# A change to a kernel

A Trainium2 kernel in raw Bass. Each change is traced through the code before it is run; then its result is given, and at the end why.

## The inputs

From the reference program:

~~~python
kernel_name = 'mk_seq_preln_d1_jaxref_r8_1cd66c'
~~~

The reference program's inputs, by name, type and shape:

~~~text
L0_attn_x: float32 [16, 256, 128]
L0_attn_Wq: float32 [8, 128, 128]
L0_attn_bq: float32 [8, 128]
L0_attn_Wk: float32 [8, 128, 128]
L0_attn_bk: float32 [8, 128]
L0_attn_Wv: float32 [8, 128, 128]
L0_attn_bv: float32 [8, 128]
L0_attn_Wo: float32 [8, 128, 128]
L0_attn_bo: float32 [8, 128]
L0_attn_g1: float32 [8, 128]
L0_attn_be1: float32 [8, 128]
L0_attn_g2: float32 [8, 128]
L0_attn_be2: float32 [8, 128]
L0_attn_W1: float32 [8, 128, 512]
L0_attn_c1: float32 [8, 512]
L0_attn_W2: float32 [8, 512, 128]
L0_attn_c2: float32 [8, 128]
L0_attn_gf: float32 [128]
L0_attn_bef: float32 [128]
L0_ffn_gamma: float32 [128]
L0_ffn_beta: float32 [128]
L0_ffn_router_w: float32 [8, 128]
L0_ffn_W1: float32 [8, 128, 512]
L0_ffn_W2: float32 [8, 512, 128]
~~~

## The kernel

This version passes the check below. Parts that the changes do not touch are left out, as marked.

~~~python
from contextlib import ExitStack
import numpy as np
import concourse.bass as bass
from concourse import mybir
F32 = mybir.dt.float32
F32R = mybir.dt.float32r
ALU = mybir.AluOpType
ACT = mybir.ActivationFunctionType
AX = mybir.AxisListType
P = 128
LAYERS = 8
EXPERTS = 8
HEADS, HEAD = 16, 8
FF = 4
HALVES = 8
T = 4
N = T * P
# ... lines 18 to 24 left out
KVW = P + HEADS
VW = P + 2
C_GIN, C_BIN = 0, 8
C_G1, C_B1 = 16, 24
C_BQ = 32
C_C1 = 40
C_GAMMA, C_BETA = 72, 73
C_END = 74
GROUPS = ((0, 1, 2), (3,))
PAIR_TOKENS = 2 * N
GROUP_OF = {p: g for g, ps_ in enumerate(GROUPS) for p in ps_}
REGION = [PAIR_TOKENS * len(ps_) for ps_ in GROUPS]
BLOCKS = [2 * PAIR_TOKENS * len(ps_) // P + EXPERTS - 1 for ps_ in GROUPS]
GROUP_ROWS = [EXPERTS * REGION[g] + (EXPERTS - 1) * P for g in range(len(GROUPS))]
GROUP_BASE = [sum(GROUP_ROWS[:g]) for g in range(len(GROUPS))]
XROWS = sum(GROUP_ROWS)
XW = P + 2
TOKENS = HALVES * N
# ... lines 43 to 50 stand in the diff
        for ps_ in GROUPS for i in range(len(ps_))]
STAGE = [SURE[p] if p in [ps_[0] for ps_ in GROUPS] else SURE[p] - SURE[p - 1] for p in range(PAIRS)]
FIRST = [sum(STAGE[:p]) for p in range(PAIRS)]
N_BLOCKS = sum(STAGE)
SECOND_GROUP = FIRST[GROUPS[1][0]]
EARLY = 2 * len(GROUPS[0])
STAGE_OF = [p for p in range(PAIRS) for _ in range(STAGE[p])]
BIG = 1e30
RSQRT_START = float(0x5f3759df)
ROWS = 8
R_GIN, R_BIN, R_BO = 0, 1, 2
R_G1, R_B1, R_C2 = 3, 4, 5
R_BK = 6
def wait(eng, sem, count):
    if not isinstance(count, int) or count > 0:
        eng.wait_ge(sem, count)
def wait_apart(eng, sem, count, passed):
    wait(eng, sem, count)
    if not isinstance(count, int):
        eng.sem_inc(passed, 1)
def upto(l, s, h, per=1, base=0):
    return l * (HALVES * per) + per * (2 * s + h + 1 + base)
# ... lines 73 to 98 left out
def build(nc, x, rows, cols, wqkv, wo, w1, w2, router, out):
    ctx = ExitStack()
    with ctx:
        def sb(name, shape, dt=F32):
            return ctx.enter_context(nc.sbuf_tensor(name, shape, dt))
        def sem(name):
            return ctx.enter_context(nc.semaphore(name))
        bank = [ctx.enter_context(nc.psum_tensor("ps01", [P, 2, 512], F32)),
                ctx.enter_context(nc.psum_tensor("ps23", [P, 2, 512], F32)),
                ctx.enter_context(nc.psum_tensor("ps45", [P, 2, 512], F32)),
                ctx.enter_context(nc.psum_tensor("ps67", [P, 2, 512], F32))]
        def ps(b):
            return bank[b // 2][:, b % 2, :]
        x_all = sb("x_all", [P, HALVES, T, P])
# ... lines 113 to 115 left out
        ident = sb("ident", [P, P])
# ... lines 117 to 184 left out
        xn_t = [sb(f"xn_t{k}", [P, N]) for k in range(2)]
# ... lines 186 to 200 left out
        earlier = sb("earlier", [P, P], BF16)
# ... lines 202 to 264 left out
        s2_done, stat2_done, mv2_done, x2_done, xt_lo_done = (sem(n) for n in ("s2_done", "stat2_done", "mv2_done", "x2_done", "xt_lo_done"))
# ... lines 266 to 268 left out
        offset_done, mv0_done, std0_done, outer_done, bef_in = (
            sem(n) for n in ("offset_done", "mv0_done", "std0_done", "outer_done", "bef_in"))
        p_step, mvg_done, std_done, fin_ready = (sem(n) for n in ("p_step", "mvg_done", "std_done", "fin_ready"))
        xn_done, xrow_done, fin_scaled = sem("xn_done"), sem("xrow_done"), sem("fin_scaled")
        ft_mm, xnt_done = sem("ft_mm"), sem("xnt_done")
        r_prep, rb_mm, rb_done, r_mm, r_sub, r_ex, r_step = (
            sem(n) for n in ("r_prep", "rb_mm", "rb_done", "r_mm", "r_sub", "r_ex", "r_step"))
        member_done, count_done, rank_mm, over_done, slot_done, table_done = (
            sem(n) for n in ("member_done", "count_done", "rank_mm", "over_done", "slot_done", "table_done"))
        filled, w2_all_in = sem("filled"), sem("w2_all_in")
        sent = [sem(f"sent{k}") for k in range(XROW)]
        block_in = [sem(f"block_in{k}") for k in range(RING)]
        xf_mm, x_t_done, up_mm, up_done, down_mm, y_done = (
            sem(n) for n in ("xf_mm", "x_t_done", "up_mm", "up_done", "down_mm", "y_done"))
        y_sent = [sem(f"y_sent{k}") for k in range(YB)]
        y_in = [sem(f"y_in{k}") for k in range(1 + HALVES - EARLY)]
        y_added, z_done = sem("y_added"), sem("z_done")
        def first_norm(u):
            return hid[u % 2][:, u // 2, :].rearrange("p (t n) -> p t n", t=T)
        LAST = LAYERS - 1
# ... lines 289 to 295 stand in the diff
        block = ctx.enter_context(nc.Block())
        @block.sync
        def _(sp):
            def load_raw(l):
                if not isinstance(l, int) or l > 0:
                    wait_apart(sp, qkv_split, l * 8, sp_passed)
                    wait_apart(sp, w1_scaled, l * 8, sp_passed)
                    wait_apart(sp, bias_mm, l * 8, sp_passed)
                sp.dma_start(raw_qkv[:, :], wqkv[bass.ds(l, 1)].rearrange("l p n -> (l p) n")).then_inc(raw_in, 16)
                sp.dma_start(raw_w1[:, :], w1[bass.ds(l, 1)].rearrange("l p n -> (l p) n")).then_inc(raw_in, 16)
            def set_qkv(l):
                wait_apart(sp, qkv_split, l * 8 + 8, sp_passed)
                wait_apart(sp, kvp_mm, upto(l, -1, 1), sp_passed)
                sp.dma_start(this_qkv[:, :, :].bitcast(F32), next_qkv[:, :, :].bitcast(F32)).then_inc(qkv_in, 16)
            def set_wo(l):
                if l < LAST:
                    wait_apart(sp, wo_mm, upto(l, -1, 1), sp_passed)
# ... lines 313 to 330 left out
            sp.dma_start(x_all[:, 0], x[0]).then_inc(x_in[0], 16)
            sp.dma_start(col[:, :], cols).then_inc(col_in, 16)
            load_raw(0)
            sp.dma_start(x_all[:, 1], x[1]).then_inc(x_in[1], 16)
            load_rows(0, 0)
            for u in range(2, HALVES):
                sp.dma_start(x_all[:, u], x[u]).then_inc(x_in[u], 16)
# ... lines 338 to 379 left out
            def load_weights(b):
# ... lines 381 to 385 left out
                elif 2 <= b < 6:
                    sp.wait_ge(outer_done, b - 1)
# ... lines 388 to 393 left out
            def load_block(b):
                p = STAGE_OF[b]
                at = b - FIRST[p]
                if at == 0:
                    for ahead in range(LEAD):
                        load_weights(b + ahead)
                    for k in range(XROW):
                        wait(sp, sent[k], 16 * 2 * T * times(k, XROW, 2 * (p + 1)))
                if b >= RING:
                    sp.wait_ge(y_done, b - RING + 1)
                sp.dma_start(xblk[b % RING][:, :], xs[bass.ds(starts.pop(b), P), :]).then_inc(block_in[b % RING], 16)
                if at + LEAD < STAGE[p]:
                    load_weights(b + LEAD)
            def load_results(u):
                if u in (0, EARLY):
                    last = SECOND_GROUP if u == 0 else N_BLOCKS
                    for k in range(YB):
                        sp.wait_ge(y_sent[k], 16 * times(k, YB, last))
                if u == 0:
                    sp.wait_ge(kvp_mm, upto(LAST, 3, 1))
                for k in two:
                    sp.dma_start(loaded(u, k),
                                 ys[k * TOKENS + u * N:k * TOKENS + u * N + N].rearrange("(t p) n -> p t n", p=P)
                                 ).then_inc(y_in[max(u - EARLY + 1, 0)], 16)
            def store(u):
                sp.wait_ge(y_added, u + 1)
# ... lines 420 to 428 stand in the diff
                load_results(u)
            for u in range(EARLY - 2, HALVES):
                store(u)
            sp.wait_ge(out_done, 16 * HALVES)
        @block.gpsimd
        def _(pool):
            g = nc.gpsimd
            g.memset(ident[:, :], 0.0).then_inc(const_step, 1)
            g.memset(mask[:, :], 1.0).then_inc(const_step, 1)
            g.memset(order[:, :], 1.0).then_inc(const_step, 1)
            g.memset(ones[:, :], 1.0).then_inc(const_step, 1)
            g.memset(neg_half[:, :], -0.5).then_inc(const_step, 1)
            for h in two:
                g.memset(v[h][:, :, P:VW], 1.0).then_inc(const_step, 1)
            pool.wait_ge(const_step, 7)
            g.affine_select(out=ident[:, :], in_=ident[:, :], compare_op=ALU.not_equal, fill=1.0, base=0,
                            pattern=[[-1, P]], channel_multiplier=1).then_inc(const_step, 1)
# ... lines 446 to 544 left out
            def resid_f(l, s, h):
                lw = layer_at(l, s) % 2
                wait_apart(pool, x1_done, upto(l, s, h), pool_passed)
                wait_apart(pool, s2_done, upto(l, s - 1, h), pool_passed)
# ... lines 549 to 593 left out
            def offset_input(u):
# ... lines 595 to 597 left out
                g.tensor_tensor(x_all[:, u], x_all[:, u], bef[:, :].unsqueeze(1).to_broadcast([P, T, P]),
# ... lines 599 to 608 left out
            def sum_inv(p):
                pool.wait_ge(mvg_done, 2 * p + 2)
                g.tensor_scalar(g_neg[p][:, :], f_mv[1][p][:, :, 0], -1.0, 0.0, ALU.mult, ALU.add)
                link(g.tensor_scalar(n_var[p][:, :], f_mv[1][p][:, :, 1], 1.0 + EPS, EPS * EPS, ALU.mult, ALU.add))
                link(g.tensor_tensor(n_std[p][:, :], n_var[p][:, :], half8[:, :], ALU.pow))
                g.tensor_tensor(n_shift[p][:, :], n_std[p][:, :], g_neg[p][:, :], ALU.mult).then_inc(std_done, 1)
            def slot(l, ring, s, first, last):
# ... lines 616 to 639 left out
                if p2:
                    inv_std2(l, s - 2, 0)
                    scale_resid(l, s - 2, 0)
                    if last and s == 3:
                        sum_inv(0)
# ... lines 645 to 692 left out
            for b in range(N_BLOCKS):
                send_block(b)
                for p, first, per in ((2, THIRD, THIRDS), (3, FOURTH, FOURTHS)):
# ... lines 696 to 699 left out
        def _(act):
# ... lines 701 to 719 left out
            def split_x1(l, s, h):
                wait(act, t1_mm, upto(l, s, h))
                wait(act, w1_mm, upto(l, s - 1, h, per=FF))
                a.activation(x1_hi[h][:, :], ps(7 if h == 0 else 0), ACT.Copy).then_inc(x1_hi_done, 1)
# ... lines 724 to 728 left out
                    if c == 0:
                        wait(act, w2_mm, upto(l, s - 1, h))
                    wait_apart(act, w1_mm, upto(l, s, h, per=FF) - (FF - 1 - c), act_passed)
                    a.activation(hid[h][:, c, :], ps(3 + h + c), ACT.Gelu,
                                 bias=col[:, bass.ds(lw * FF + (C_C1 + c), 1)]).then_inc(hid_done, 1)
            def copy_att(l, s, h):
                wait(act, attt_mm, upto(l, s, h))
                wait(act, wo_mm, upto(l, s - 1, h))
                a.activation(att_t[h][:, :], ps(2 * h), ACT.Copy).then_inc(attt_sb, 1)
            def split_xt(l, s, h):
                wait(act, t2_mm, flipped_upto(l, s, h))
                wait(act, kvp_mm, upto(l, s, h))
                a.activation(xt_hi[:, half_at(l, s, h)], ps(4 + h), ACT.Copy).then_inc(xt_hi_done, 1)
            def scale_rows(i, src, dst, tile_sem):
                for t in range(T):
                    ins = a.activation(dst[:, t, :], src[:, t, :], ACT.Identity, bias=shift[i][:, t:t + 1],
                                       scale=rstd[i][:, t:t + 1])
                ins.then_inc(tile_sem, 1)
# ... lines 747 to 753 stand in the diff
            def norm2(l, s, h):
                wait(act, rstd2_done, upto(l, s, h, base=8))
                scale_rows(2 + h, s2[h], s2[h], x2_done)
            def last_norm2(s, h):
                act.wait_ge(rstd2_done, upto(LAST, s, h, base=8))
                for t in range(T):
                    at = h * T + t
                    ins = a.activation(s2[h][:, t, :], s2[h][:, t, :], ACT.Identity, bias=g_shift[s][:, at:at + 1],
                                       scale=g_std[s][:, at:at + 1])
                ins.then_inc(x2_done, 1)
            def start(u):
                act.wait_ge(rstd2_done, u + 1)
                scale_rows(2 + u, x_all[:, u], first_norm(u), x2_done)
            def start_split(u):
                wait(act, t2_mm, u + 1)
                a.activation(xt_hi[:, u], ps(START_BANK[u]), ACT.Copy).then_inc(xt_hi_done, 1)
            act.wait_ge(raw_in, 32)
            a.activation(this_qkv[:, 0, :], raw_qkv[:, :], ACT.Copy).then_inc(qkv_split, 4)
# ... lines 772 to 777 left out
            def slot(l, s, first, last):
# ... lines 779 to 788 left out
                if last and s == 3:
                    feature_rows(0)
                    feature_rows(1)
# ... lines 792 to 811 left out
                flips = p2 and not final(l, s - 2)
                if flips:
# ... lines 814 to 817 left out
                if flips:
# ... lines 819 to 822 left out
            def token_tiles(u, tiles):
                p, at = u // 2, (u % 2) * T
                act.wait_ge(std_done, p + 1)
                if u >= XROW:
                    act.wait_ge(sent[u % XROW], 16 * 2 * T * (u // XROW))
                for t in tiles:
                    a.activation(xrow[u % XROW][:, 0, t, 0:P], x_all[:, u, t, :], ACT.Identity,
                                 bias=n_shift[p][:, at + t:at + t + 1], scale=n_std[p][:, at + t:at + t + 1]
                                 ).then_inc(xn_done, 1)
            def token_copy(u):
                act.wait_ge(xn_done, (u + 1) * T)
                a.activation(xrow[u % XROW][:, 1, :, 0:P], xrow[u % XROW][:, 0, :, 0:P], ACT.Copy).then_inc(xrow_done, 1)
            def token_rows(u):
                token_tiles(u, range(T))
                token_copy(u)
            def keep_sum(u):
                p, at = u // 2, (u % 2) * T
                act.wait_ge(fin_ready, p + 1)
                for t in range(T):
                    ins = a.activation(x_all[:, u, t, :], x_all[:, u, t, :], ACT.Identity,
# ... lines 843 to 862 left out
            token_rows(1)
            norm1(LAST, 3, 0)
            norm1(LAST, 3, 1)
            split_x1(LAST, 3, 0)
            split_x1(LAST, 3, 1)
            gelu(LAST, 3, 0)
            gelu(LAST, 3, 1)
            feature_rows(2)
            feature_rows(3)
            token_rows(2)
            exponentials(1)
            token_rows(3)
            block_features(0)
            block_features(1)
            for b in range(N_BLOCKS):
                silu(b)
                if b + 2 < N_BLOCKS:
# ... lines 880 to 910 stand in the diff
        @block.vector
        def _(dve):
            d = nc.vector
            stats = [0]
            def moments(i, src, stats, mvs, count):
                for t in range(T):
                    ins = d.bn_stats(stat[i][:, t, :], src[:, t, :])
                ins.then_inc(stats, 1)
                wait_apart(dve, stats, count, dve_passed)
                for t in range(T):
                    ins = d.bn_aggr(mv[i][:, t, :], stat[i][:, t, :])
                ins.then_inc(mvs, 1)
            def keys_values(l, s, h):
                ring = layer_at(l, s) % 2
                wait(dve, kvp_mm, upto(l, s, h))
                wait(dve, kvm_mm, upto(l, s - 1, h))
                for half in two:
# ... lines 928 to 955 left out
            def attend(l, s, h):
                wait(dve, att_mm, upto(l, s, h))
                wait(dve, attt_mm, upto(l, s - 1, h))
                src = bank[h][:, :, 0:2 * KVW].rearrange("p b (t n) -> p b t n", t=2)
# ... lines 960 to 987 left out
            def add_res2(l, s, h):
                wait(dve, w2_mm, upto(l, s, h))
                wait(dve, resf_done, upto(l, s, h))
                if l * SLOTS + s > 0 and not final(l, s - 1):
                    wait(dve, t2_mm, flipped_upto(l, s - 1, h))
                if l == LAST and s == 3:
                    dve.wait_ge(z_done, h + 1)
                else:
                    wait(dve, resa_mul, upto(l, s - 1, h))
                d.tensor_tensor(s2[h][:, :, :], ps(down_bank(l, s, h)).rearrange("p (t n) -> p t n", t=T),
                                res_f[h][:, :, :], ALU.add).then_inc(s2_done, 1)
            def moments2(l, s, h):
                wait(dve, s2_done, upto(l, s, h))
                wait(dve, rstd2_done, upto(l, s - 1, h, base=8))
                moments(2 + h, s2[h], stat2_done, mv2_done, upto(l, s, h, base=8))
# ... lines 1003 to 1020 left out
            def start(u):
                dve.wait_ge(x_in[u], 16)
                moments(2 + u, x_all[:, u], stat2_done, mv2_done, u + 1)
# ... lines 1024 to 1075 left out
            def sum_inv(p):
                dve.wait_ge(mvg_done, 2 * p + 2)
                d.tensor_scalar(g_neg[p][:, :], f_mv[1][p][:, :, 0], -1.0, None, ALU.mult)
                link(d.tensor_scalar(n_var[p][:, :], f_mv[1][p][:, :, 1], 1.0 + EPS, EPS * EPS, ALU.mult, ALU.add))
                rsqrt(n_std[p][:, :], n_var[p][:, :])
                d.tensor_tensor(n_shift[p][:, :], n_std[p][:, :], g_neg[p][:, :], ALU.mult).then_inc(std_done, 1)
# ... lines 1082 to 1086 left out
            def outer_residual(u):
                p, at = u // 2, (u % 2) * T
                if u < 4:
                    dve.wait_ge(std0_done, u + 1)
                dve.wait_ge(offset_done, u + 1)
                dve.wait_ge(last_in, 80)
                for t in range(T):
                    ins = d.scalar_tensor_tensor(out=res_a[:, u, t, :], in0=res_a[:, u, t, :],
                                                 scalar=f_mv[0][p][:, at + t, 0:1],
                                                 in1=end_g1[:, 0, :], op0=ALU.subtract, op1=ALU.mult)
                link(ins)
                for t in range(T):
                    ins = d.scalar_tensor_tensor(out=x_all[:, u, t, :], in0=res_a[:, u, t, :],
                                                 scalar=f_std[p][:, at + t:at + t + 1],
                                                 in1=x_all[:, u, t, :], op0=ALU.mult, op1=ALU.add)
                ins.then_inc(outer_done, 1)
            def sum_moments(u):
                dve.wait_ge(outer_done, u + 1)
                half_moments(1, u, x_all, mvg_done)
            def slot(l, ring, s, first, last):
                p1, p2 = not first or s >= 1, not first or s >= 2
                flips = p2 and not final(l, s - 2)
# ... lines 1109 to 1119 left out
                if p2:
                    add_res2(l, s - 2, 1)
# ... lines 1122 to 1125 left out
                if p2:
                    moments2(l, s - 2, 0)
# ... lines 1128 to 1137 left out
                if last and s == 3:
                    sum_moments(1)
                    moments2(l, s - 2, 1)
                    logits(0)
                    first_choice(0)
                    second_choice(0)
                    add_res2(l, s - 1, 0)
# ... lines 1145 to 1156 left out
                if p2:
                    moments2(l, s - 2, 1)
# ... lines 1159 to 1166 left out
                if flips:
                    lo_xt(l, s - 2, 0)
                if p1:
                    add_res2(l, s - 1, 0)
# ... lines 1171 to 1176 left out
                if last and s == 2:
                    outer_residual(0)
                if flips:
                    lo_xt(l, s - 2, 1)
                if last and s == 2:
                    outer_residual(1)
            def last_ffn_residual(h):
                dve.wait_ge(x1_done, upto(LAST, 3, h))
                dve.wait_ge(s2_done, upto(LAST, 2, h))
                g1, b1 = (row[:, LAST % 2, kind:kind + 1, :].to_broadcast([P, T, P]) for kind in (R_G1, R_B1))
                link(d.tensor_tensor(res_f[h][:, :, :], s1[h][:, :, :], g1, ALU.mult))
                d.tensor_tensor(res_f[h][:, :, :], res_f[h][:, :, :], b1, ALU.add).then_inc(resf_done, 1)
            def last_residual(u):
                dve.wait_ge(x2_done, upto(LAST, u // 2, u % 2, base=8))
                link(d.tensor_tensor(res_a[:, u], s2[u % 2][:, :, :], end_gin.to_broadcast([P, T, P]), ALU.mult))
                d.tensor_tensor(res_a[:, u], res_a[:, u], end_bin.to_broadcast([P, T, P]), ALU.add).then_inc(z_done, 1)
                dve.wait_ge(z_done, u - T + 1)
            def over_experts(x):
                return x.unsqueeze(2).to_broadcast([P, 2 * T, EXPERTS])
            def logits(p):
                k = p % 2
                dve.wait_ge(std_done, p + 1)
                if p == 0:
                    dve.wait_ge(rb_done, 1)
                link(d.tensor_tensor(offset[k][:, :, :], over_experts(n_shift[p][:, :]),
                                     r_bias[:, 1:2, :].to_broadcast([P, 2 * T, EXPERTS]), ALU.mult))
                link(d.tensor_tensor(offset[k][:, :, :], offset[k][:, :, :],
                                     r_bias[:, 0:1, :].to_broadcast([P, 2 * T, EXPERTS]), ALU.add))
                dve.wait_ge(r_mm, p + 1)
                link(d.tensor_tensor(raw[:, :, :], ps(1)[:, 0:2 * T * EXPERTS].rearrange("p (t e) -> p t e", t=2 * T),
                                     over_experts(n_std[p][:, :]), ALU.mult))
                link(d.tensor_tensor(raw[:, :, :], raw[:, :, :], offset[k][:, :, :], ALU.add))
                link(d.tensor_reduce(mx[:, :], raw[:, :, :], AX.X, ALU.max))
                link(d.tensor_tensor(rel[:, :, 0:EXPERTS], raw[:, :, :], over_experts(mx[:, :]), ALU.subtract))
# ... lines 1211 to 1216 left out
            def routing(p):
                first_choice(p)
                second_choice(p)
            def first_choice(p):
                if p == 0:
                    dve.wait_ge(const_done, 2)
                choose(rel[:, :, 0:EXPERTS], 0)
                link(d.scalar_tensor_tensor(out=rest[:, :, :], in0=best[:, 0, :, :], scalar=-BIG,
                                            in1=rel[:, :, 0:EXPERTS], op0=ALU.mult, op1=ALU.add))
                d.tensor_reduce(rel[:, :, EXPERTS], rest[:, :, :], AX.X, ALU.max).then_inc(r_sub, 1)
            def second_choice(p):
                dve.wait_ge(r_sub, p + 1)
                link(d.tensor_tensor(rest[:, :, :], rest[:, :, :], over_experts(rel[:, :, EXPERTS]), ALU.subtract))
                choose(rest[:, :, :], 1)
                d.tensor_tensor(member[:, :, :], best[:, 0, :, :], best[:, 1, :, :], ALU.add).then_inc(member_done, 1)
                dve.wait_ge(member_done, p + 1)
                link(d.tensor_reduce(counted[p][:, :], member[:, :, :].rearrange("p t e -> p e t"), AX.X, ALU.add))
                if p not in [ps_[0] for ps_ in GROUPS]:
                    link(d.tensor_tensor(counted[p][:, :], counted[p][:, :], counted[p - 1][:, :], ALU.add))
                d.tensor_copy(counted_bf[p][:, :], counted[p][:, :]).then_inc(count_done, 1)
            def slots(p):
# ... lines 1238 to 1240 left out
                rank = ps(1)[:, 2 * T * EXPERTS:4 * T * EXPERTS].rearrange("p (t e) -> p t e", t=2 * T)
                link(d.tensor_tensor(place[:, :, :], rank,
# ... lines 1243 to 1266 left out
            def table(p):
# ... lines 1268 to 1308 left out
            def add_results(u):
                dve.wait_ge(y_in[max(u - EARLY + 1, 0)], 32 * (EARLY if u < EARLY else 1))
                dve.wait_ge(fin_scaled, u + 1)
                link(d.tensor_tensor(x_all[:, u], x_all[:, u], loaded(u, 0), ALU.add))
                d.tensor_tensor(x_all[:, u], x_all[:, u], loaded(u, 1), ALU.add).then_inc(y_added, 1)
            for l in range(LAYERS):
                for s in range(SLOTS):
                    slot(l, l % 2, s, l == 0, l == LAST)
            lo_x1(LAST, 3, 0)
            add_res2(LAST, 2, 1)
            lo_x1(LAST, 3, 1)
            outer_residual(2)
            outer_residual(3)
            sum_moments(2)
            sum_moments(3)
            sum_inv(1)
            table(0)
            moments2(LAST, 2, 0)
            logits(1)
            routing(1)
            slots(1)
# ... lines 1330 to 1396 stand in the diff
                elif b >= N_BLOCKS - 3:
                    add_results(b - N_BLOCKS + 3)
            for u in range(3, HALVES):
                add_results(u)
        @block.tensor
        def _(pe):
            t_ = nc.tensor
            def three(out_, a_hi, a_lo, b_hi, b_lo):
                t_.matmul(out_, a_hi, b_hi, start=True, stop=False)
                t_.matmul(out_, a_hi, b_lo, start=False, stop=False)
                return t_.matmul(out_, a_lo, b_hi, start=False, stop=True)
            def project(l, s, h, first, last):
                u, of = half_at(l, s, h), layer_at(l, s)
                qkv = next_qkv if of == LAST else this_qkv
                if begins_layer(l, s) and h == 0:
                    if first or of == LAST:
                        pe.wait_ge(qkv_split, of * 8 + 8)
# ... lines 1414 to 1416 left out
                if h == 1:
                    wait(pe, s2_done, upto(l, s - 2, 0))
# ... lines 1419 to 1430 left out
            def key_value(l, s, h):
                wait(pe, k_done, upto(l, s, h))
                wait(pe, v_done, upto(l, s, h))
                for q in two:
                    for t in two:
                        ins = t_.matmul(ps(1 + h)[:, q * 256:q * 256 + P + 1], kt[h][:, 2 * q + t, :],
                                        v[h][:, 2 * q + t, 0:P + 1], start=t == 0, stop=t == 1)
                ins.then_inc(kvm_mm, 1)
            def attention(l, s, h, first):
                wait(pe, kv_done, upto(l, s, h))
                wait(pe, qt_done, upto(l, s, h))
                if h == 0:
                    wait(pe, x1_lo_done, upto(l, s - 1, 1))
                else:
                    wait(pe, hid_done, upto(l, s - 1, 0, per=FF) - 3)
                for t in range(T):
                    ins = t_.matmul(bank[h][:, t // 2, (t % 2) * KVW:(t % 2 + 1) * KVW], qt[h][:, t * P:(t + 1) * P],
                                    kv[h][:, t // 2, :], start=True, stop=True)
                ins.then_inc(att_mm, 1)
            def flip(b, src):
                for t in range(T):
                    ins = t_.transpose(ps(b)[:, t * P:(t + 1) * P], src[:, t, :], ident[:, :])
                return ins
            def flips(u):
# ... lines 1455 to 1467 stand in the diff
            def out_proj(l, s, h):
                of = layer_at(l, s)
                o = last_wo if of == LAST else this_wo
                if begins_layer(l, s) and h == 0:
                    pe.wait_ge(last_in if of == LAST else wo_in, 80 if of == LAST else of * 16 + 16)
                wait(pe, attt_sb, upto(l, s, h))
                wait(pe, hid_done, upto(l, s - 1, 1, per=FF) - h)
                for t in range(T):
                    ins = t_.matmul(ps(7 - h)[:, t * P:(t + 1) * P], att_t[h][:, t * P:(t + 1) * P], o[:, :],
                                    start=True, stop=True)
                ins.then_inc(wo_mm, 1)
            def flip_x1(l, s, h, tail=False):
                wait(pe, x1_done, upto(l, s, h))
                if h == 1 and not tail:
                    wait(pe, qt_done, upto(l, s + 1, 0))
                flip(7 if h == 0 else 0, s1[h]).then_inc(t1_mm, 1)
            def ff_up(l, s, h, between=None):
# ... lines 1485 to 1492 left out
                for c in range(FF):
                    chunk = slice(c * P, (c + 1) * P)
                    if h == 0 and c == 3:
                        wait(pe, s2_done, upto(l, s - 1, 1))
                    if h == 1 and c < 3:
                        wait(pe, hid_done, upto(l, s, 0, per=FF) - 2 + c)
                    if l == LAST and s == 2 and h == 0 and 1 <= c < 3:
                        pe.wait_ge(xnt_done, c)
# ... lines 1501 to 1504 left out
            def ff_down(l, s, h, between=None):
# ... lines 1506 to 1512 left out
                for t in range(T):
                    for c in range(FF):
                        ins = t_.matmul(ps(down_bank(l, s, h))[:, t * P:(t + 1) * P], hid[h][:, c, t * P:(t + 1) * P],
# ... lines 1516 to 1519 left out
            def flip_x2(l, s, h):
                wait(pe, x2_done, upto(l, s, h, base=8))
                wait(pe, hid_done, upto(l, s + 1, 1, per=FF) - 3 + h)
                flip(4 + h, s2[h]).then_inc(t2_mm, 1)
            def bias_products(l):
# ... lines 1525 to 1529 left out
                t_.matmul(b[:, 0:2 * P], boff[:, :], raw_qkv[:, P:QKV], start=True, stop=True)
                t_.matmul(b[:, 256:257], raw_qkv[:, 0:P], col[:, bass.ds(l + C_BIN, 1)], start=True, stop=True)
                for c in range(FF):
                    ins = t_.matmul(b[:, 260 + c:261 + c], raw_w1[:, c * P:(c + 1) * P], col[:, bass.ds(l + C_B1, 1)],
                                    start=True, stop=True)
                ins.then_inc(bias_mm, 8)
            def router_bias():
                pe.wait_ge(r_prep, 2)
                t_.matmul(ps(1)[:, 0:EXPERTS], boff[:, :], r_raw[:, :], start=True, stop=True)
                t_.matmul(ps(1)[:, EXPERTS:2 * EXPERTS], ones[:, :], r_sc[:, :], start=True, stop=True).then_inc(rb_mm, 1)
            pe.wait_ge(const_done, 1)
            def start(u):
# ... lines 1542 to 1546 left out
                flip(START_BANK[u], first_norm(u)).then_inc(t2_mm, 1)
# ... lines 1548 to 1550 left out
            def slot(l, s, first, last):
# ... lines 1552 to 1562 left out
                if last and s == 3:
                    flips(0)
                    flips(1)
# ... lines 1566 to 1584 left out
                if last and s == 3:
                    router_product(0)
# ... lines 1587 to 1597 left out
            def router_product(p):
                pe.wait_ge(xnt_done, 2 * p + 2)
                wait(pe, over_done, p)
                if p == 0:
                    pe.wait_ge(att_done, upto(LAST, 3, 0))
                for j in range(2 * T):
                    ins = t_.matmul(ps(1)[:, j * EXPERTS:(j + 1) * EXPERTS],
                                    xn_t[j // T][:, j % T * P:(j % T + 1) * P], r_sc[:, :], start=True, stop=True)
                ins.then_inc(r_mm, 1)
            def rank(p):
                pe.wait_ge(member_done, p + 1)
                if p == 0:
                    pe.wait_ge(const_done, 2)
                begins = p in [ps_[0] for ps_ in GROUPS]
                if not begins:
                    pe.wait_ge(count_done, p)
                for j in range(2 * T):
                    place_of = ps(1)[:, (2 * T + j) * EXPERTS:(2 * T + j + 1) * EXPERTS]
                    last = j == 0 and begins
                    ins = t_.matmul(place_of, earlier[:, :], member[:, j, :], start=True, stop=last)
                    for i in range(j):
                        ins = t_.matmul(place_of, ones_bf[:, :], member[:, i, :], start=False,
                                        stop=begins and i == j - 1)
                    if not begins:
                        ins = t_.matmul(place_of, ones_bf[:, :], counted_bf[p - 1][:, :], start=False, stop=True)
                pe.wait_ge(count_done, p + 1)
                t_.matmul(ps(1)[:, 4 * T * EXPERTS:4 * T * EXPERTS + EXPERTS], ones_bf[:, :],
                          counted_bf[p][:, :], start=True, stop=True).then_inc(rank_mm, 1)
            def keep_warm(times):
                for _ in range(times):
                    t_.matmul(ps(7)[:, P:2 * P], ident[:, :], ident[:, :], start=True, stop=True)
            def flip_block(b):
                pe.wait_ge(block_in[b % RING], 32 * (b // RING + 1))
                if b == 0:
                    pe.wait_ge(attt_sb, upto(LAST, 3, 1))
                wait(pe, x_t_done, b)
                t_.transpose(ps(2)[:, 0:P], xblk[b % RING][:, 0:P], ident[:, :]).then_inc(xf_mm, 1)
            def block_up(b):
                pe.wait_ge(x_t_done, b + 1)
                if b < 2:
                    pe.wait_ge(hid_done, upto(LAST, 3, 1, per=FF))
                wait(pe, up_done, b - 1)
                for c in range(FF):
                    ins = t_.matmul(ps(4 + b % 2)[:, c * P:(c + 1) * P], w1_slot(b % RING)[:, c * P:(c + 1) * P],
                                    x_t(b % 2), start=True, stop=True)
                ins.then_inc(up_mm, 1)
            def block_down(b):
                p = STAGE_OF[b]
                at = b - FIRST[p]
                if b == 0:
                    pe.wait_ge(w2_all_in, 16)
                if at == 0:
                    pe.wait_ge(table_done, p + 1)
                expert = pe.value_load(expert_of[p][0:1, at:at + 1], min_val=0, max_val=EXPERTS - 1)
                pe.wait_ge(up_done, b + 1)
                wait(pe, y_done, b - 1)
                for c in range(FF):
                    ins = t_.matmul(ps(6 + b % 2)[:, 0:P], hid[b % 2][:, 0, c * P:(c + 1) * P],
                                    w2_all[:, bass.ds(expert, 1), c, :], start=c == 0, stop=c == FF - 1)
                ins.then_inc(down_mm, 1)
            for l in range(LAYERS):
                for s in range(SLOTS):
                    slot(l, s, l == 0, l == LAST)
            rank(0)
            ff_down(LAST, 2, 1)
            flip_x1(LAST, 3, 0, tail=True)
            flip_x1(LAST, 3, 1, tail=True)
            ff_up(LAST, 3, 0)
            ff_up(LAST, 3, 1)
            ff_down(LAST, 3, 0)
            flips(2)
            flips(3)
            ff_down(LAST, 3, 1, between=lambda: router_product(1))
            keep_warm(12)
            rank(1)
            keep_warm(6)
            flip_block(0)
# ... lines 1675 to 1695 stand in the diff
    a = {k: np.ascontiguousarray(np.asarray(v)) for k, v in inputs.items()}
    ones, zeros = np.ones((1, P), np.float32), np.zeros((1, P), np.float32)
    A = "L0_attn_"
    def halves(y):
        return np.ascontiguousarray(y.reshape(HALVES, T, P, P).transpose(0, 2, 1, 3))
    gin, bin_ = np.concatenate([ones, a[A + "g2"]]), np.concatenate([zeros, a[A + "be2"]])
    rows = np.stack([gin, bin_, np.concatenate([a[A + "bo"], zeros]),
                     np.concatenate([a[A + "g1"], a[A + "gf"][None]]), np.concatenate([a[A + "be1"], a[A + "bef"][None]]),
                     np.concatenate([a[A + "c2"], zeros]), np.concatenate([a[A + "bk"], zeros]),
                     np.concatenate([a[A + "bv"], zeros])], axis=1).reshape(LAYERS + 1, ROWS * P)
    cols = np.concatenate([gin[:LAYERS], bin_[:LAYERS], a[A + "g1"], a[A + "be1"], a[A + "bq"],
                           a[A + "c1"].reshape(LAYERS * FF, P), a["L0_ffn_gamma"][None], a["L0_ffn_beta"][None]]).T
    arrays = {
        "x": halves(a[A + "x"].reshape(-1, P)),
        "rows": rows,
        "cols": cols,
        "wqkv": np.concatenate([a[A + "Wq"], a[A + "Wk"], a[A + "Wv"]], axis=2),
        "wo": a[A + "Wo"],
# ... lines 1714 to 1725 left out
~~~

## The check

Each version is built for the chip and then run in the instruction-level simulator with its race detector on. The run must end, and the outputs must be finite and agree with the reference within bounds. A version can fail by a data race, a semaphore race, a deadlock, NaN or inf, wrong values, a read of memory that it has not written, or a refusal by the build. The simulator fills memory that was never written with NaN and refuses most reads of bytes that still belong to an earlier tile.

## Change 1, to the kernel above

~~~diff
--- before.py
+++ after.py
@@ -43,8 +43,8 @@
 FILLS = LAYERS - 2
 FILL = XROWS // P // FILLS
 RING, YB, XROW = 8, 22, 4
-THIRD, THIRDS = 12, 16
-FOURTH, FOURTHS = 30, 16
+THIRD, THIRDS = 11, 16
+FOURTH, FOURTHS = 31, 16
 ENTRIES, LEAD = 4, 5
 PAIR_BLOCKS = 2 * PAIR_TOKENS // P
 SURE = [(i + 1) * PAIR_BLOCKS + (EXPERTS - 1) * (1 if i + 1 == len(ps_) else -1)
@@ -289,7 +289,8 @@
         def times(k, ring, n):
             return (n - k + ring - 1) // ring if n > k else 0
         def flip_bank(u):
-            return 4 + u % 2 if u < 4 else (0, 3)[u % 2]
+            return 4 + u % 2
+        late_features = bank[3][:, :, 2 * P:4 * P]
         START_BANK = (4, 5, 6, 7, 6, 7, 4, 5)
         def down_bank(l, s, h):
             return 3 if h == 0 else 0 if l == LAST and s == 3 else 6
@@ -420,9 +421,8 @@
                 sp.dma_start(out[u], x_all[:, u]).then_inc(out_done, 16)
             for b in range(N_BLOCKS):
                 load_block(b)
-                u, odd = divmod(b - (N_BLOCKS - 2 - 2 * EARLY), 2)
-                if 0 <= u < EARLY and not odd:
-                    load_results(u)
+                if b >= N_BLOCKS - 2 - EARLY and b < N_BLOCKS - 2:
+                    load_results(b - N_BLOCKS + 2 + EARLY)
             for u in range(EARLY - 2):
                 store(u)
             for u in range(EARLY, HALVES):
@@ -747,7 +747,11 @@
             def feature_rows(u):
                 act.wait_ge(ft_mm, u + 1)
                 wait(act, r_mm, u // 2)
-                a.activation(xn_t[u % 2][:, :], ps(flip_bank(u)), ACT.Copy).then_inc(xnt_done, 1)
+                if u < 4:
+                    a.activation(xn_t[u % 2][:, :], ps(flip_bank(u)), ACT.Copy).then_inc(xnt_done, 1)
+                else:
+                    a.activation(xn_t[u % 2][:, :].rearrange("p (k n) -> p k n", k=2), late_features, ACT.Copy
+                                 ).then_inc(xnt_done, 1)
             def norm1(l, s, h):
                 wait(act, rstd1_done, upto(l, s, h))
                 scale_rows(h, s1[h], s1[h], x1_done)
@@ -880,31 +884,31 @@
                     block_features(b + 2)
                 if b in (0, 1):
                     last_norm2(2, b)
-                elif b in (7, 8):
-                    feature_rows(b - 3)
-                elif b in (9, 10):
-                    token_tiles(4, range(2 * (b - 9), 2 * (b - 8)))
+                elif b in (6, 7):
+                    feature_rows(b - 2)
+                elif b in (8, 9):
+                    token_tiles(4, range(2 * (b - 8), 2 * (b - 7)))
+                elif b == 10:
+                    token_copy(4)
                 elif b == 11:
-                    token_copy(4)
-                elif b == 12:
                     exponentials(2)
-                elif b in (13, 14):
-                    token_tiles(5, range(2 * (b - 13), 2 * (b - 12)))
-                    if b == 14:
+                elif b in (12, 13):
+                    token_tiles(5, range(2 * (b - 12), 2 * (b - 11)))
+                    if b == 13:
                         token_copy(5)
-                elif b in (16, 17):
-                    last_norm2(3, b - 16)
-                elif b in (23, 24):
-                    feature_rows(b - 17)
-                elif b in (25, 26):
-                    token_tiles(6, range(2 * (b - 25), 2 * (b - 24)))
-                elif b == 27:
+                elif b in (17, 18):
+                    last_norm2(3, b - 17)
+                elif b in (24, 25):
+                    feature_rows(b - 18)
+                elif b in (27, 28):
+                    token_tiles(6, range(2 * (b - 27), 2 * (b - 26)))
+                elif b == 29:
                     token_copy(6)
-                elif b == 29:
+                elif b == 30:
                     exponentials(3)
-                elif b in (30, 31):
-                    token_tiles(7, range(2 * (b - 30), 2 * (b - 29)))
-                elif b == 32:
+                elif b in (31, 32):
+                    token_tiles(7, range(2 * (b - 31), 2 * (b - 30)))
+                elif b == 33:
                     token_copy(7)
                 elif b in range(61, 61 + 2 * HALVES, 2):
                     keep_sum((b - 61) // 2)
@@ -1330,67 +1334,67 @@
             weights(1)
             moments2(LAST, 2, 1)
             last_inv(2)
-            last_ffn_residual(0)
-            last_ffn_residual(1)
+            table(1)
             for b in range(N_BLOCKS):
                 block_result(b)
-                if b in (0, 1):
-                    last_residual(4 + b)
-                    add_res2(LAST, 3, b)
-                elif b == 2:
-                    table(1)
-                elif b == 3:
+                if b == 0:
+                    last_residual(4)
+                    last_residual(5)
+                elif b == 1:
                     stack_moments(4)
                     stack_moments(5)
-                elif b == 4:
+                elif b == 2:
                     stack_inv(2)
-                elif b in (5, 6):
-                    outer_residual(b - 1)
-                elif b == 7:
+                elif b in (3, 4):
+                    outer_residual(b + 1)
+                elif b == 5:
                     sum_moments(4)
                     sum_moments(5)
+                elif b == 6:
+                    sum_inv(2)
                 elif b == 8:
-                    sum_inv(2)
+                    logits(2)
                 elif b == 9:
-                    logits(2)
+                    first_choice(2)
                 elif b == 10:
-                    first_choice(2)
-                elif b == 11:
                     second_choice(2)
+                elif b in (11, 13):
+                    last_ffn_residual(b // 13)
+                    add_res2(LAST, 3, b // 13)
                 elif b == 12:
-                    moments2(LAST, 3, 0)
-                    moments2(LAST, 3, 1)
-                elif b == 13:
                     slots(2)
                     weights(2)
                 elif b == 14:
+                    moments2(LAST, 3, 0)
+                    moments2(LAST, 3, 1)
+                elif b == 15:
                     last_inv(3)
-                elif b == 15:
+                elif b == 16:
                     table(2)
-                elif b in (17, 18):
-                    last_residual(b - 11)
-                elif b == 19:
+                elif b in (18, 19):
+                    last_residual(b - 12)
+                elif b == 20:
                     stack_moments(6)
                     stack_moments(7)
-                elif b == 20:
+                elif b == 21:
                     stack_inv(3)
-                elif b in (21, 22):
-                    outer_residual(b - 15)
-                elif b == 23:
+                elif b in (22, 23):
+                    outer_residual(b - 16)
+                elif b == 24:
                     sum_moments(6)
                     sum_moments(7)
-                elif b == 24:
+                elif b == 25:
                     sum_inv(3)
-                elif b == 26:
+                elif b == 27:
                     logits(3)
-                elif b == 27:
+                elif b == 28:
                     first_choice(3)
-                elif b == 28:
+                elif b == 29:
                     second_choice(3)
-                elif b == 30:
+                elif b == 31:
                     slots(3)
                     weights(3)
-                elif b == 32:
+                elif b == 33:
                     table(3)
                 elif b in (50, 52, 54, 56):
                     keep_inv((b - 50) // 2)
@@ -1455,13 +1459,16 @@
                 pe.wait_ge(outer_done, u + 1)
                 if u < 2:
                     pe.wait_ge(v_done, upto(LAST, 3, 1))
-                elif u < 4:
+                else:
                     pe.wait_ge(hid_done, upto(LAST, 3, 1, per=FF))
-                elif u < 6:
-                    pe.wait_ge(s2_done, upto(LAST, 3, 1))
-                if u >= 2:
                     pe.wait_ge(xnt_done, u - 1)
                 flip(flip_bank(u), x_all[:, u]).then_inc(ft_mm, 1)
+            def late_flips(u):
+                pe.wait_ge(outer_done, u + 1)
+                pe.wait_ge(xnt_done, u)
+                for t in range(T):
+                    ins = t_.transpose(late_features[:, t // 2, t % 2 * P:(t % 2 + 1) * P], x_all[:, u, t, :], ident[:, :])
+                ins.then_inc(ft_mm, 1)
             def flip_att(l, s, h):
                 wait(pe, att_done, upto(l, s, h))
                 flip(2 * h, att[h]).then_inc(attt_mm, 1)
@@ -1675,21 +1682,21 @@
             flip_block(1)
             block_up(0)
             for b in range(N_BLOCKS):
-                if b in (7, 8):
-                    flips(b - 3)
-                elif b in (23, 24):
-                    flips(b - 17)
+                if b in (6, 7):
+                    late_flips(b - 2)
+                elif b in (24, 25):
+                    late_flips(b - 18)
                 if b + 2 == FIRST[2]:
                     keep_warm(8)
                 if b + 2 < N_BLOCKS:
                     flip_block(b + 2)
                 if b + 1 < N_BLOCKS:
                     block_up(b + 1)
-                if b in (13, 30):
-                    rank(2 if b == 13 else 3)
+                if b in (12, 31):
+                    rank(2 if b == 12 else 3)
                 block_down(b)
-                if b in (9, 26):
-                    router_product(2 if b == 9 else 3)
+                if b in (8, 27):
+                    router_product(2 if b == 8 else 3)
 def kernel(**inputs):
     import concourse.bacc as _bacc
     from concourse.bass_utils import run_bass_kernel_spmd as _run
~~~

### Trace

1. The diff, hunk by hunk.
 - Constants: `THIRD` 12→11, `FOURTH` 30→31 (GpSimd loop positions).
 - `flip_bank` is now 4/5 only. `late_features = bank[3][:, :, 2P:4P]` is columns 256:512 of banks 6 and 7.
 - SP: `load_results(0..5)` moves to consecutive blocks.
 - ACT: `feature_rows(4..7)` reads `late_features`, and the schedule is renumbered.
 - DVE: `last_ffn_residual` leaves the prologue for b=11,13, together with `add_res2(LAST,3,h)`. `table(1)` enters the prologue. The rest is renumbered.
 - PE: `flips` loses its u≥4 cases, `late_flips` is new, and `rank` and `router_product` move.

2. Constants. `PAIR_BLOCKS` = 2·1024/128 = 16. SURE = 9, 25, 55, 23. STAGE = 9, 16, 30, 23. FIRST = 0, 9, 25, 55. `N_BLOCKS` = 78 and `SECOND_GROUP` = 55.

3. Shapes of the late path. `late_features` is [P,2,256]. `late_flips` puts tile t at [t//2, (t%2)·128 : +128]. `xn_t` is [P,512], split `(k n)` with k=2, so tile t lands at k·256+(t%2)·128 = t·128, as `router_product` reads it. Each transpose stays inside one bank in fp32. ACT reads two banks with one instruction, which the Trainium skill's errata page allows on trn2, and ACT may read PSUM. Legal.

4. Are columns 256:512 of banks 6/7 free at PE b=6? Earlier writers include `ff_up` chunks (`ps(3+h+c)`: bank 6 for (0,3) and (1,2), bank 7 for (1,3)), `out_proj`, `flip_x1` and `down_bank(LAST,2,1)` = 6. `block_up(0)` waits `hid_done, upto(LAST,3,1,per=FF)`, so GELU has read its chunks. The bank 6 result of ff_down(2,1) is covered by `s2_done` before c==3 of ff_up(3,0). `block_down` touches columns 0:128 and `keep_warm` touches 128:256. No byte overlaps.

5. Reuse of those bytes. late_flips(5) waits xnt_done ≥ 5, the value reached when feature_rows(4) has read them; late_flips(6) needs 6; late_flips(7) needs 7. late_flips(4) waits 4, and no earlier late reader exists. feature_rows(u) waits ft_mm u+1, raised by the last of four transposes; matmuls complete in program order. `xn_t` overwrite: feature_rows(4) waits r_mm ≥ 2, feature_rows(6) waits 3. Ordered.

6. Do the accumulation bits suffer? block_down(6) clears the bits of bank 6 at c=0, while late features may still be unread there. Clearing alters bits, not data, as the Trainium skill's PSUM page states. PE never puts a transpose between c=0 and c=3 of a `block_down`, so no partial sum loses its bits. Closed.

7. Same bank, different columns. At PE b=6, block_down(5) has only required y_done ≥ 4, and outer_done ≥ 5 proves only DVE's b=3. The reader of block 4 or 5 (bank 6 or 7, columns 0:128) may run during late_flips(4). ACT's read of both banks may also run beside block_down(6). The Trainium skill calls this a collision on silicon. Does the check catch it? The passing kernel has the same shape: at b=23 `keep_warm(8)` writes `ps(7)[:, P:2P]`; the last waits are in block_down(22), y_done ≥ 21, so block 21's result in bank 7 is not proven read. That version passes, so disjoint columns of a bank are apparently compared by bytes. This stays a residual risk.

8. Removed waits. The old `s2_done, upto(LAST,3,1)` protected banks 0 and 3, where ff_down(LAST,3,·) results sit. Those are now read at DVE b=11 (bank 3) and b=13 (bank 0). Later printed PE writers use 2 (flip_block), 4/5, 6/7 and 1. None touches 0 or 3. `flips` for u=2,3 keeps hid_done and xnt_done u-1.

9. DVE b=0: last_residual(5) needs ACT's last_norm2(2,1) at ACT b=1. ACT needs silu(1), from block_up(1) at PE b=0, then block_features(3), from flip_block(3) at PE b=1. Before it, block_down(0) needs up_done 1 and y_done -1 (skipped). rstd2 comes from last_inv(2) in the prologue. No cycle.

10. Third pair. outer_residual(4),(5) run at DVE b=3,4, late_flips at PE b=6,7. ACT b=6: silu(6), block_features(8), with flip_block(8) following late_flips(4), then feature_rows(4). PE b=7 waits xnt_done 5, available. ACT b=7 gives 6. PE b=8 runs block_down(8), then router_product(2). DVE b=8 runs block_result(8), then logits(2), needing std_done 3 (b=6) and r_mm 3. first_choice is at 9, ACT exponentials at 11, second_choice at 10, PE rank(2) before block_down(12), and DVE slots(2) after block_result(12). GpSimd waits at b=11 for DVE b=12 and ACT b=13, and `YB` = 22 result buffers leave room. SP needs the sends only at b=25. Progress is assured on printed lines.

11. Fourth pair. moments2 at 14, last_inv(3) at 15, ACT last_norm2(3,·) at 17,18, DVE last_residual at 18,19, outer at 22,23, flips at 24,25, sum_inv at 25, token_tiles(6) at 27, router and logits at 27, second_choice at 29, exponentials at 30, rank and slots at 31, token_copy(7) at 33. GpSimd begins at 31; blocks 31 to 33 reuse result buffers of blocks 9 to 11. The first use of pair 3 is b=55. No cycle.

12. Delayed residual. `b // 13` gives 0 at 11 and 1 at 13. last_ffn_residual(h) raises resf_done to the value add_res2(LAST,3,h) waits for. z_done ≥ h+1 holds from b=0, so overwriting s2[h] follows its last read. moments2 at 14 waits s2_done. Do `s1` or `res_f` share bytes with w1 slots or result buffers filled before b=13? The printed `load_weights` line waits on outer_done for slots 2 to 5 only; the allocations and remaining lines are left out. Open, not a finding.

13. table(1) runs after slots(1) and weights(1) as before, and its body is left out; block 9 still waits table_done 2.

14. SP results: u=0..5 at b=70..75. load_block(75) needs y_done 68. DVE waits at b=75 in add_results(0) for y_in[0] ≥ 192, with at least 75 results already done. All six loads can issue. Their y_sent waits cover the first 55 blocks, whose rows they read. Closed.

15. Weighing. No certain failure follows from printed lines. The riskiest access is late_flips into banks 6/7: `pe.wait_ge(xnt_done, u)` closes it by bytes, and bank sharing already exists through `keep_warm`. Unseen aliasing of `s1`/`res_f` and a stricter bank check are the remaining doubts. A pass is expected.

Verdict before the run: it passes the check (chance of passing: 73 in 100).

### Result

The version failed with a data race.

~~~text
PsumBankConflict: PSUM bank conflict (core 0): PE WRITE(ps67) and the earlier DVE READ(ps67) both use PSUM bank 6, partitions 0-31, and nothing orders them: the earlier instruction is DVE instruction #2398 and engine PE is only synchronized with DVE instructions through #2396.
Prior Instruction I-13255 : DVE TensorScalarPtr out=[dt.float32@kt1_set:[[512, 128], [1, 128]]] in=[dt.float32@ps67_set:[[1024, 128], [1, 128]], dt.float32@xblk4_set+129:[[130, 128], [1, 1]]] op0=AluOpType.mult reverse0=False op1=AluOpType.bypass reverse1=False apply_transpose=False is_tensor_scalar_addr=False is_scalar_tensor_tensor=False is_tensor_tensor_scan=False negate_second_output=False  update:S[y_done]++1
Current Instruction I-20075 :  PE Matmult wait:S[xnt_done]>=4 out=[dt.float32@ps67_set+256:[[1024, 128], [1, 128]]] in=[dt.float32@ident_set:[[128, 128], [1, 128]], dt.float32@x_all_set+2048:[[4096, 128], [1, 128]]] start_tensor_calc=True stop_tensor_calc=True is_transpose=True tile_size=(128, 128) tile_position=(0, 0) 
~~~

## Trying a fix

Step 7 found this. PE's `late_flips(4)` (I-20075, bank 6 from column 256, `xnt_done` >= 4) meets DVE instruction #2398, which reads bank 6 and raises `y_done`; PE is synchronized only through #2396. Banks need ordering on three more sides: `keep_warm(8)`, the ACT reads against `block_down`, and ACT against DVE.

~~~diff
--- before.py
+++ after.py
@@ -1683,4 +1683,6 @@
             block_up(0)
             for b in range(N_BLOCKS):
+                if b in (6, 7, 24, 25):
+                    pe.wait_ge(y_done, b)
                 if b in (6, 7):
                     late_flips(b - 2)
@@ -1688,4 +1690,5 @@
                     late_flips(b - 18)
                 if b + 2 == FIRST[2]:
+                    pe.wait_ge(y_done, b - 1)
                     keep_warm(8)
                 if b + 2 < N_BLOCKS:
@@ -1695,4 +1698,8 @@
                 if b in (12, 31):
                     rank(2 if b == 12 else 3)
+                if b in (6, 7):
+                    pe.wait_ge(xnt_done, b - 1)
+                elif b in (24, 25):
+                    pe.wait_ge(xnt_done, b - 17)
                 block_down(b)
                 if b in (8, 27):
~~~

`y_done` >= b proves every earlier block result read before both banks are flipped into. `xnt_done` 5 to 8 ends the ACT read before `block_down`, hence before DVE's next `block_result`. At b=23, `y_done` >= 22 covers block 21 for `keep_warm(8)`, which the moved flips no longer cover. ACT needs only `flip_block(b + 2)`, already issued, so no cycle appears. The left-out allocations, which may alias `s1` or `res_f`, remain the main risk. Chance of passing: 77 in 100.

The patched version passed the check.

The pass bears out the patch as a cure: both banks are drained before each `late_flips`, and the ACT read ends before `block_down`. No run tested the `keep_warm(8)` wait or the `xnt_done` waits alone, and the patched version was not run on a chip. "ACT needs only `flip_block(b + 2)`" is false: `feature_rows` also waits `ft_mm` and `r_mm`, both raised by work already issued.

## Why change 1 failed

The check's message states the rule: accesses of two engines to one PSUM bank and partition range must be ordered, whatever columns they use. Before the change, the flips for u ≥ 4 went to banks 0 and 3 behind `s2_done`, so they shared no bank with `block_down` results.

A chip would be harmed too, if the accesses overlap in time: the Trainium skill's PSUM page reports `PSUM_COLLISION` and wrong read data even for disjoint columns of one bank and quadrant.

The trace in hindsight. Step 7 held the failing pair and let it go because the passing kernel seemed to have the same shape at b=23. It does not. There `flips(b - 17)` runs `flips(6)` before `keep_warm(8)` and waits `outer_done` ≥ 7, raised by `outer_residual(6)` at DVE b=21, after `block_result(21)`. Block 21's read of bank 7 was ordered, so the pass gave no ground for "apparently compared by bytes".

The change moves those flips to b=24, which leaves `keep_warm(8)` at b=23 with `y_done` ≥ 21 and block 21's read unproven. The patched version asks for 22 there; no run showed this conflict by itself.

Step 4's "No byte overlaps" used the wrong unit, and step 15's "closes it by bytes" repeats that: `xnt_done` orders ACT's feature reads, but not DVE's reads of the latest block results. Step 15's claim that bank sharing "already exists through `keep_warm`" falls with step 7: that sharing was ordered. The doubt of step 12 about aliasing of `s1` and `res_f` brought no failure in the passing run.

To carry over. When a PSUM access moves into a bank and quadrant that another engine also uses, even in other columns, count that engine's semaphore against every wait before the access, and see that its next access there is ordered after this one. Before calling a passing neighbour unordered, include every wait that its engine passes before it, such as the one on `outer_done` in `flips(6)`, and not only those of `block_down`.
